# A change to a kernel

A Trainium2 kernel in raw Bass. Each change is traced through the code before it is run; then its result is given, and at the end why.

## The inputs

From the reference program:

~~~python
kernel_name = 'mk_seq_postln_d1_jaxref_r8_c4c50a'
~~~

The reference program's inputs, by name, type and shape:

~~~text
L0_attn_x: float32 [2, 1024, 256]
L0_attn_w_aq: float32 [4, 4, 256, 128]
L0_attn_w_ak: float32 [4, 256, 128]
L0_attn_w_av: float32 [4, 256, 128]
L0_attn_w_ao: float32 [4, 4, 128, 256]
L0_ffn_gate_w: float32 [256, 64]
L0_ffn_bias: float32 [64]
L0_ffn_w_gate: float32 [64, 256, 96]
L0_ffn_w_up: float32 [64, 256, 96]
L0_ffn_w_down: float32 [64, 96, 256]
L0_ffn_ws_gate: float32 [256, 96]
L0_ffn_ws_up: float32 [256, 96]
L0_ffn_ws_down: float32 [96, 256]
~~~

## The kernel

This version passes the check below. Parts that the changes do not touch are left out, as marked.

~~~python
from contextlib import ExitStack
import numpy as np
import concourse.bass as bass
from concourse import mybir
ALU = mybir.AluOpType
ACT = mybir.ActivationFunctionType
AX_X = mybir.AxisListType.X
F32 = mybir.dt.float32
F32R = mybir.dt.float32r
BF16 = mybir.dt.bfloat16
U32 = mybir.dt.uint32
P = 128
B, T, M = 2, 1024, 256
G, H, D = 4, 4, 128
NT = T // P
TILES = B * NT
MC = M // P
HD = H * D
NEG = -1e30
EPS = 1e-5
E, K, F = 64, 6, 96
EG, KG = 8, 4
SCALE = 2.5
CAP = 2 * (256 * K // E)
PAIRS = E // 2
HOMES = 28
SLOT_CUTS = (0, 2, 8, 16, PAIRS)
SLOT_CHUNKS = len(SLOT_CUTS) - 1
CHUNK_AT = {n: g for g, n in enumerate(SLOT_CUTS[:-1])}
EB = 4
TURNS = 2
TABLES = 2 * TURNS
HALF = P // 2
TOKENS = B * T
TABLE = TOKENS + P
FINAL = 8
PER_ROW = TOKENS // P // FINAL
W_AT, T_AT, ROW = M, M + E, M + E + 4
FAR = 1.0e5
ABOVE, GONE = 1e30, -3e38
SLOTS = E * HALF
UNITS = TILES * G
HEADS = UNITS * H
PTB = 3
LAG = 2
RING = 3
XB = 3
POOL_TILES = range(4, NT)
BLOCKS = ["K", "V", 0, 1, 2, 3]
SPLIT_AT = {("xt", 0): ["K"], ("qkt", 0, "K"): [0], ("qkt", 0, 0): [1, "V"], ("score", 0, 0): [2, 3]}
BLOCKS_IN_TURN = [n for names in SPLIT_AT.values() for n in names]
def blocks(u):
    return u // G % NT + 1
BETWEEN = [
    (("qkt", 1), 0, (1, 0, 0, 0)),
    (("proj", 2), 0, (2, 1, 1, 1)),
    (("qkt", 2), 0, (6, 5, 4, 4)),
    (("proj", 3), 0, (6, 6, 5, 5)),
    (("qkt", 3), 0, (8, 8, 8, 8)),
    (("xt",), 1, (6, 7, 7, 6)),
    (("proj", "K"), 1, (10, 9, 9, 9)),
    (("qkt", "K"), 1, (12, 11, 11, 11)),
    (("proj", 0), 1, (12, 11, 12, 11)),
    (("qkt", 0), 1, (13, 13, 14, 14)),
    (("proj", 1), 1, (13, 13, 14, 14)),
    (("proj", "V"), 1, (14, 12, 14, 14)),
    (("pick", 6), -2, (1, 1, 0, 0)),
    (("pick", 7), -2, (1, 1, 1, 1)),
    (("count",), -2, (2, 1, 2, 2)),
    (("place",), -2, (3, 3, 3, 3)),
    (("outproj",), -1, (6, 7, 6, 6)),
# ... lines 72 to 84 left out
AT_START = [("qkt", "K"), ("proj", 0), ("qkt", 0), ("proj", 1), ("proj", "V")]
def schedule():
    seq, waiting = [], []
    def product():
        u, j = waiting.pop(0)
        seq.append(("pv", u, j))
        if j == blocks(u) - 1:
            seq.append(("omul", u))
    def lagging(n):
        u, h = divmod(n, H)
        for j in range(-(-h * blocks(u) // H), -(-(h + 1) * blocks(u) // H)):
            seq.append(("ptrans", u, j))
            waiting.append((u, j))
            if len(waiting) > LAG:
                product()
            yield j
    def drain(below):
        while waiting and waiting[0][0] < below:
            product()
    def misc(i, at):
        out = []
        for step, ahead, heads in BETWEEN:
            tile = i + ahead
            if heads[min(i % NT, len(heads) - 1)] != at or not 0 <= tile < TILES:
                continue
            if not (ahead == 1 and tile % NT == 0 and step in AT_START):
                out.append((step[0], tile) + step[1:])
        return out
    late = H + 1
    for n in range(HEADS):
        u, h = divmod(n, H)
        i, g = divmod(u, G)
        if n % (NT * G * H) == 0:
            if i == 0:
                seq += [("xt", 0), ("proj", 0, "K")]
            seq += [("qkt", i, "K"), ("proj", i, 0)]
            if i:
                for m in range(n - late, n):
                    for _ in lagging(m):
                        pass
                drain(u)
            seq += [("qkt", i, 0), ("proj", i, 1), ("proj", i, "V")]
        seq.append(("score", u, h))
        before = n - late
        first = True
        if before >= 0 and before // (NT * G * H) == n // (NT * G * H):
            for _ in lagging(before):
                if first:
                    seq.append(("exp", u, h))
                first = False
        if first:
            seq.append(("exp", u, h))
        if (g, h) == (1, 2):
            drain(i * G)
        seq += misc(i, n % (G * H))
    p = TILES - 1
    seq += [("pick", p - 1, 6), ("pick", p - 1, 7), ("count", p - 1), ("place", p - 1)]
    for m in range(HEADS - late, HEADS):
        for _ in lagging(m):
            pass
    drain(UNITS)
    seq += [(s, p) for s in ("outproj", "norm", "x1t", "rtr")] + [("pick", p, n) for n in range(8)]
    seq += [(s, p) for s in ("count", "place", "shared", "ht", "sd")]
    return seq
def by_pool(step):
    return step[1] % NT in POOL_TILES
RINGED = ("xt", "proj", "qkt", "ptrans", "outproj", "x1t", "rtr", "ht", "count", "sd")
def ring_places(seq):
    places, n = {}, 0
    for s in seq:
        if s[0] in RINGED:
            places[s] = (n % RING, n // RING)
            n += 1
    return places
SEQ = schedule()
PLACE = ring_places(SEQ)
PT_AT = {s[1:]: n for n, s in enumerate(s for s in SEQ if s[0] == "ptrans")}
PT_ALL = len(PT_AT)
PROJ_AT = {s[1:]: n for n, s in enumerate(s for s in SEQ if s[0] == "proj")}
ROPE_AT = {k: n for n, k in enumerate(k for k in PROJ_AT if k[1] != "V")}
QKT_AT = {s[1:]: n for n, s in enumerate(s for s in SEQ if s[0] == "qkt")}
assert [s[1:] for s in SEQ if s[0] == "qkt"] == list(ROPE_AT)
def build(nc, x, w_aq, w_ak, w_av, w_ao, gate_w, bias, w_gate, w_up, w_down, ws_gate, ws_up, ws_down,
          rope_cos, rope_sin, out):
    slot_rows = nc.dram_tensor("slot_rows", (E * HALF, ROW), F32, kind="Internal").ap()
    inverses = nc.dram_tensor("inverses", (2, P * H), F32, kind="Internal").ap()
    sums = nc.dram_tensor("sums", (TABLES * TABLE, M), F32, kind="Internal").ap()
    xf = x.rearrange("b t m -> (b t) m")
    of = out.rearrange("b t m -> (b t) m")
    with ExitStack() as ctx:
        def sb(name, shape, dt, where=ctx):
            return where.enter_context(nc.sbuf_tensor(name, shape, dt))
        def sem(name):
            return ctx.enter_context(nc.semaphore(name))
        ident = sb("ident", [P, P], F32)
        ident_bf = sb("ident_bf", [P, P], BF16)
        causal_bf = sb("causal_bf", [P, P], BF16)
        before_bf = sb("before_bf", [P, P], BF16)
        ones_bf = sb("ones_bf", [P, P], BF16)
        minus_half = sb("minus_half", [P, 1], F32)
        slots_left = sb("slots_left", [P, E], F32)
        row_base = sb("row_base", [P, PAIRS], F32)
        spare = sb("spare", [P, 1], F32)
        pool_cell = sb("pool_cell", [P, 1], F32)
        dve_cell = sb("dve_cell", [P, 1], F32)
        act_cell = sb("act_cell", [P, 1], F32)
        bias_sb = sb("bias_sb", [P, E], F32)
        blank = sb("blank", [P, ROW], F32)
        token = sb("token", [P, 1], F32)
        taken = sb("taken", [P, E], BF16)
        wr_hi = sb("wr_hi", [P, MC, 256], F32R)
        wr_lo = sb("wr_lo", [P, MC, 256], F32R)
        wsd_hi = sb("wsd_hi", [F, M], F32R)
        wsd_lo = sb("wsd_lo", [F, M], F32R)
        att = ExitStack()
        w_hi = sb("w_hi", [P, 6, H, MC, D], F32R, att)
        w_lo = sb("w_lo", [P, 6, H, MC, D], F32R, att)
        kt_hi = sb("kt_hi", [P, G, T], F32R, att)
        kt_lo = sb("kt_lo", [P, G, T], F32R, att)
        qt_hi = sb("qt_hi", [P, 2, HD], F32R, att)
        qt_lo = sb("qt_lo", [P, 2, HD], F32R, att)
        probs = sb("probs", [P, 2, H, T], F32, att)
        pt = sb("pt", [P, PTB, HD], F32, att)
        v_sb = sb("v_sb", [P, NT, G * D], F32, att)
        wo = sb("wo", [P, G * H, M], F32, att)
        ot = sb("ot", [P, G, HD], F32, att)
        cos_sb = sb("cos_sb", [P, NT, D // 2], F32, att)
        sin_sb = sb("sin_sb", [P, NT, D // 2], F32, att)
        x_sb = sb("x_sb", [P, XB, M], F32, att)
        xt_hi = sb("xt_hi", [P, MC, P], F32R, att)
        xt_lo = sb("xt_lo", [P, MC, P], F32R, att)
        q_cos = sb("q_cos", [P, H, 2, D // 2], F32, att)
        q_sin = sb("q_sin", [P, H, 2, D // 2], F32, att)
        q_rot = sb("q_rot", [P, H, 2, D // 2], F32, att)
        neg_max = sb("neg_max", [P, 8], F32, att)
        row_sum = sb("row_sum", [P, 2, H], F32, att)
        inv_sum = sb("inv_sum", [P, 2, H], F32, att)
        inv_row = sb("inv_row", [P, 2, HD], F32, att)
        row = sb("row", [P, 2, ROW], F32, att)
        y_sb = sb("y_sb", [P, M], F32, att)
        stats = sb("stats", [P, 6], F32, att)
        mean_var = sb("mean_var", [P, 2], F32, att)
        var_eps = sb("var_eps", [P, 1], F32, att)
        rstd = sb("rstd", [P, 1], F32, att)
        x1t_hi = sb("x1t_hi", [P, MC, P], F32R, att)
        x1t_lo = sb("x1t_lo", [P, MC, P], F32R, att)
        sig = sb("sig", [P, E + F], F32, att)
        hid = sb("hid", [P, F], F32, att)
        ht_hi = sb("ht_hi", [F, P], F32R, att)
        ht_lo = sb("ht_lo", [F, P], F32R, att)
        z_sb = sb("z_sb", [P, M], F32, att)
        biased = sb("biased", [P, E], F32, att)
        top2 = sb("top2", [P, EG, 8], F32, att)
        group = sb("group", [P, EG + KG], F32, att)
        group_top = sb("group_top", [P, 8], F32, att)
        group_left = sb("group_left", [P, EG + KG], F32, att)
        barred = sb("barred", [P, EG], F32, att)
        open_ = sb("open_", [P, E + 8 - K], F32, att)
        top8 = sb("top8", [P, 8], F32, att)
# ... lines 244 to 274 left out
        s_ps = ctx.enter_context(nc.psum_tensor("s_ps", [P, 2, T], F32))
        o_ps = ctx.enter_context(nc.psum_tensor("o_ps", [P, 512], F32))
        ring = ctx.enter_context(nc.psum_tensor("ring", [P, RING, 512], F32))
# ... lines 278 to 308 left out
        pv_done = sem("pv_done")
        inv_ready = sem("inv_ready")
        inv_stored = sem("inv_stored")
        inv_loaded = [sem(f"inv_loaded{n}") for n in range(2)]
        o_ready = sem("o_ready")
        attn_ready = sem("attn_ready")
# ... lines 315 to 352 left out
        def score_cols(n):
            few = blocks(n // H) <= 4
            start = 512 * (n // 2 % 2) if few else 0
            return slice(start, start + blocks(n // H) * P)
        def scores_used(n):
            few = blocks(n // H) <= 4 and (n < 2 or blocks((n - 2) // H) <= 4)
            return n - 3 if few else n - 1
        GATE_UP = 2 * 2 * MC * F
        def gate_up_weights(n, e, c):
            return wexp[:, n % HOMES, 0:GATE_UP].rearrange("p (e a c f) -> p e a c f", e=2, a=2, c=MC)[:, e, :, c, :]
        def down_weights(n, e):
            return wexp[0:F, n % HOMES, GATE_UP + e * M:GATE_UP + (e + 1) * M]
        def bytes_of(*tiles):
            return sum(int(np.prod(z.shape[1:])) * 4 for z in tiles)
# ... lines 367 to 372 left out
        PASSES = ((0, 0), (0, 1), (1, 0))
        def read(eng, step):
            r, turn = PLACE[step]
            eng.wait_ge(ring_read[r], turn + 1)
        def reader(ins, step):
            ins.then_inc(ring_read[PLACE[step][0]], 1)
        def bank(step):
            return ring[:, PLACE[step][0], :]
        def wide(ap, n):
            return ap.rearrange("p (a x) -> p a x", a=1).to_broadcast([P, n, ap.shape[1]])
        def used(eng, semaphore, n):
            if n > 0:
                eng.wait_ge(semaphore, n)
        def x_bank(n):
            return s_ps[:, 0, n % 2 * 512:n % 2 * 512 + MC * P]
        def gate_bank(n):
            return s_ps[:, 1, n % 2 * 512:n % 2 * 512 + 2 * F]
        def hidden_bank(n):
            return (o_ps[0:F, 0:P], ring[0:F, 2, 0:P])[n % 2]
        def down_bank(n):
            return ring[:, n % 2, 0:M]
        def sum_rows(c):
            if c % 2 == 1:
                return fsum[:, c, 0, :]
            return (ring[:, 0, :], ring[:, 1, :], ring[:, 2, :], o_ps[:, :])[c // 2]
# ... lines 398 to 402 left out
        def _(sp):
            def load_x(i):
                sp.dma_start(x_sb[:, i % XB, :], xf[i * P:(i + 1) * P, :]).then_inc(x_loaded[i % XB], 16)
            load_x(0)
            for name in BLOCKS_IN_TURN:
                n = BLOCKS.index(name)
                src = {"K": w_ak, "V": w_av}.get(name)
                src = w_aq[name] if src is None else src
                sp.dma_start(w_raw[:, n, :].rearrange("p (h y) -> p h y", h=H),
# ... lines 412 to 429 left out
            def load_pair(n):
                k = n % HOMES
                for a, w in enumerate((w_gate, w_up)):
                    dst = wexp[:, k, 0:GATE_UP].rearrange("p (e a y) -> p e a y", e=2, a=2)[:, :, a, :]
                    sp.dma_start(dst, w[2 * n:2 * n + 2, :, :].rearrange("e (p c) f -> p e (c f)", c=MC)
                                 ).then_inc(experts_loaded[k], 16)
                sp.dma_start(wexp[0:F, k, GATE_UP:].rearrange("f (e m) -> f e m", e=2),
                             w_down[2 * n:2 * n + 2, :, :].rearrange("e f m -> f e m")
                             ).then_inc(experts_loaded[k], 16)
            def homes_in(*tiles):
                return min(bytes_of(*tiles) // bytes_of_home, HOMES)
            def blank_sums(i):
                sp.dma_start(table_rows[i * P:(i + 1) * P, 1:, :],
                             blank[:, 0:M].rearrange("p (a r) -> p a r", a=1).to_broadcast([P, TABLES - 1, M])
                             ).then_inc(experts_blank, 16)
# ... lines 445 to 448 left out
            for s in SEQ:
                if s[0] == "xt" and 1 <= s[1] < TILES - 1:
                    i = s[1] + 1
                    if i >= XB:
                        sp.wait_ge(var_ready, i - XB + 1)
                    load_x(i)
                if s[0] == "proj" and s[2] == 3:
                    sp.wait_ge(proj_ready, PROJ_AT[s[1:]] + 1)
                    blank_sums(s[1])
                if s == ("proj", TILES - 1, 3):
                    sp.wait_ge(proj_ready, len(PROJ_AT))
                    for n in range(homes_in(w_hi, w_lo)):
                        load_pair(n)
                if s == ("outproj", TILES - 1):
                    for n in range(homes_in(w_hi, w_lo), homes_in(w_hi, w_lo, kt_hi, kt_lo, qt_hi, qt_lo, probs)):
                        if n == homes_in(w_hi, w_lo):
                            sp.wait_ge(scores_ready, HEADS)
                        if n == homes_in(w_hi, w_lo, kt_hi, kt_lo, qt_hi, qt_lo):
                            sp.wait_ge(ptrans_ready, PT_ALL)
                        load_pair(n)
                if s[0] == "ptrans" and s[2] == 0:
                    u = s[1]
                    sp.wait_ge(inv_ready, u + 1)
                    sp.dma_start(inverses[u % 2, :].rearrange("(h p) -> p h", h=H), inv_sum[:, u % 2, :],
                                 allow_slow_non_contiguous=True).then_inc(inv_stored, 16)
                    sp.wait_ge(inv_stored, 16 * (u + 1))
                    used(sp, o_ready, u - 1)
                    sp.dma_start(inv_row[:, u % 2, :],
                                 inverses[u % 2:u % 2 + 1, :].to_broadcast([P, P * H])
                                 ).then_inc(inv_loaded[u % 2], 16)
                if s[0] == "sd":
                    i = s[1]
                    read(sp, s)
                    sp.dma_start(sums[i * P:(i + 1) * P, :], z_sb[:, :]).then_inc(z_stored, 16)
            sp.wait_ge(z_stored, 16 * TILES)
            sp.wait_ge(attention_left, 1)
            for g in range(2):
                sp.wait_ge(srow_loaded[g], 16)
            for n in range(homes_in(w_hi, w_lo, kt_hi, kt_lo, qt_hi, qt_lo, probs), PAIRS):
                used(sp, dn_ready, n - HOMES + 1)
                load_pair(n)
            for n in range(TURNS):
                sp.wait_ge(erow_sent[n], 16 * (PAIRS // TURNS))
            for c in range(FINAL):
                for a in range(TABLES):
                    sp.dma_start(fsum[:, c, a, :], token_rows[a][:, c, :]).then_inc(fsum_loaded[c], 16)
# ... lines 495 to 499 left out
        def _(pool):
            own = [0]
            def link(ins):
                own[0] += 1
                ins.then_inc(pool_own, 1)
                pool.wait_ge(pool_own, own[0])
            link(pool.memset(ident[:, :], 0.0))
            link(pool.affine_select(out=ident[:, :], in_=ident[:, :], compare_op=ALU.not_equal, fill=1.0, base=0,
                                    pattern=[[-1, P]], channel_multiplier=1))
            pool.memset(pool_cell[:, :], 0.0).then_inc(ident_ready, 1)
            link(pool.memset(blank[:, :], 0.0))
            pool.memset(blank[:, T_AT:T_AT + 1], FAR).then_inc(const_ready, 1)
            link(pool.tensor_copy(ident_bf[:, :], ident[:, :]))
            link(pool.memset(causal_bf[:, :], 0.0))
            link(pool.affine_select(out=causal_bf[:, :], in_=causal_bf[:, :], compare_op=ALU.is_ge, fill=NEG, base=0,
                                    pattern=[[-1, P]], channel_multiplier=1))
            link(pool.memset(before_bf[:, :], 0.0))
            link(pool.affine_select(out=before_bf[:, :], in_=before_bf[:, :], compare_op=ALU.is_ge, fill=1.0, base=0,
                                    pattern=[[-1, P]], channel_multiplier=1))
            link(pool.memset(ones_bf[:, :], 1.0))
            link(pool.memset(minus_half[:, :], -0.5))
            link(pool.memset(taken[:, :], 0.0))
            link(pool.memset(row[:, :, :], 0.0))
            link(pool.memset(group[:, :], ABOVE))
            link(pool.memset(open_[:, :], ABOVE))
            link(pool.iota(slots_left[:, :], pattern=[[-HALF, E]], base=SLOTS, channel_multiplier=0,
                           allow_small_or_imprecise_dtypes=True))
            for e in range(2):
                link(pool.iota(row_base[e * HALF:(e + 1) * HALF, :], pattern=[[0, PAIRS // TURNS], [2 * TABLE, TURNS]],
                               base=e * TABLE, channel_multiplier=0, allow_small_or_imprecise_dtypes=True))
            link(pool.iota(spare[:, :], pattern=[[0, 1]], base=TOKENS, channel_multiplier=1,
                           allow_small_or_imprecise_dtypes=True))
            pool.iota(token[:, :], pattern=[[0, 1]], base=-P, channel_multiplier=1,
                      allow_small_or_imprecise_dtypes=True).then_inc(const_ready, 1)
            for s in SEQ:
                if s[0] == "proj" and s[2] != "V":
                    n = ROPE_AT[s[1:]]
                    read(pool, s)
                    if n >= 1:
                        pool.wait_ge(qkt_ready, n)
                    if by_pool(s):
                        i = s[1] % NT
                        raw = q_cos[:, :, :, :].rearrange("p h a d -> p (h a) d")
                        link(pool.tensor_tensor(q_sin[:, :, :, :].rearrange("p h a d -> p (h a) d"), raw,
                                                wide(sin_sb[:, i, :], 2 * H), ALU.mult))
                        link(pool.tensor_tensor(raw, raw, wide(cos_sb[:, i, :], 2 * H), ALU.mult))
                    pool.tensor_tensor(q_rot[:, :, 0, :], q_cos[:, :, 0, :], q_sin[:, :, 1, :], ALU.subtract)
                    pool.tensor_tensor(q_rot[:, :, 1, :], q_cos[:, :, 1, :], q_sin[:, :, 0, :], ALU.add
                                       ).then_inc(rot_ready, 1)
                if s[0] == "outproj":
                    pool.wait_ge(var_ready, s[1] + 1)
                    pool.tensor_tensor(rstd[:, :], var_eps[:, :], minus_half[:, :], ALU.pow).then_inc(rstd_ready, 1)
                if s[0] == "place":
                    i = s[1]
# ... lines 554 to 561 left out
            pool.wait_ge(experts_blank, 16 * (TILES + 1))
            pool.wait_ge(z_stored, 16 * TILES)
            for n in range(PAIRS):
                if n in CHUNK_AT:
                    pool.wait_ge(slots_known, CHUNK_AT[n] + 1)
                pool.wait_ge(erow_ready, n + 1)
                used(pool, erow_sent[n % TURNS], 16 * (n // TURNS))
                pool.indirect_dma_start(
                    sums[:, :], bass.IndirectOffsetOnAxis(ap=goal_u[:, n:n + 1], axis=0),
                    erow[:, n % EB, :], None, bounds_check=TABLES * TABLE - 1, oob_is_err=True, compute_op=ALU.add
                ).then_inc(erow_sent[n % TURNS], 16)
            for c in range(FINAL):
                pool.wait_ge(fvar_ready, c + 1)
                pool.tensor_tensor(frs[:, c, :], fve[:, c, :], minus_half[:, :].to_broadcast([P, PER_ROW]), ALU.pow
                                   ).then_inc(frs_ready, 1)
        @block.scalar
        def _(act):
            def split(hi, raw):
                return act.activation(hi, raw, ACT.Copy)
            for s in SEQ:
                for name in SPLIT_AT.get(s, []):
                    n = BLOCKS.index(name)
                    act.wait_ge(w_loaded[n], 16)
                    split(w_hi_f[:, n, :], w_raw[:, n, :]).then_inc(whi_ready[n], 1)
                if s == ("score", 0, 0):
                    act.wait_ge(wr_loaded, 48)
                    split(wr_hi[:, :, :], raw_r).then_inc(wmisc_hi_ready, 1)
                    act.wait_ge(wsd_loaded, 16)
                    split(wsd_hi[:, :], raw_d).then_inc(wmisc_hi_ready, 1)
                kind = s[0]
                if kind == "xt":
                    act.wait_ge(xt_ready, s[1] + 1)
                    if s[1] >= 1:
                        act.wait_ge(proj_ready, 6 * s[1])
                    split(xt_hi[:, :, :], bank(s)[:, 0:MC * P].rearrange("p (c t) -> p c t", c=MC)
                          ).then_inc(xt_hi_ready, 1)
                if kind == "proj" and s[2] == "V":
                    act.wait_ge(proj_ready, PROJ_AT[s[1:]] + 1)
                    if s[1] == NT:
                        act.wait_ge(pv_done, PT_ALL // B)
                    reader(act.activation(v_sb[:, s[1] % NT, :], bank(s), ACT.Copy), s)
                if kind == "proj" and s[2] != "V" and by_pool(s):
                    n = ROPE_AT[s[1:]]
                    act.wait_ge(proj_ready, PROJ_AT[s[1:]] + 1)
                    if n >= 1:
                        act.wait_ge(rot_ready, n)
                    reader(act.activation(q_cos[:, :, :, :].rearrange("p h a d -> p (h a d)"), bank(s), ACT.Copy), s)
                if kind == "qkt":
                    i, name = s[1:]
                    act.wait_ge(qkt_ready, QKT_AT[s[1:]] + 1)
# ... lines 612 to 622 left out
                if kind == "exp":
# ... lines 624 to 629 left out
                    else:
                        act.wait_ge(ptrans_ready, PT_AT[(u - 2, blocks(u - 2) - 1)] + 1)
                        act.wait_ge(inv_ready, u - 1)
                    act.activation(probs[:, u % 2, h, 0:blocks(u) * P], s_ps[:, n % 2, score_cols(n)], ACT.Exp,
                                   bias=neg_max[:, n % 8:n % 8 + 1],
                                   accum_out=row_sum[:, u % 2, h:h + 1]).then_inc(probs_ready, 1)
                if kind == "ptrans":
                    n = PT_AT[s[1:]]
                    act.wait_ge(ptrans_ready, n + 1)
                    if n >= PTB:
                        act.wait_ge(pv_done, n - PTB + 1)
                    reader(act.activation(pt[:, n % PTB, :], bank(s), ACT.Copy), s)
                if kind == "x1t":
                    act.wait_ge(x1t_ready, s[1] + 1)
                    if s[1] >= 1:
                        act.wait_ge(rtr_ready, s[1])
                    split(x1t_hi[:, :, :], bank(s)[:, 0:MC * P].rearrange("p (c t) -> p c t", c=MC)
                          ).then_inc(x1t_hi_ready, 1)
                if kind == "rtr":
                    act.wait_ge(rtr_ready, s[1] + 1)
                    if s[1] >= 1:
                        act.wait_ge(picked, s[1])
                    act.activation(sig[:, :], bank(s)[:, 0:E + F], ACT.Exp, scale=-1.0).then_inc(exp_ready, 1)
                if kind == "ht":
                    act.wait_ge(ht_ready, s[1] + 1)
                    if s[1] >= 1:
                        act.wait_ge(sd_ready, s[1])
                    split(ht_hi[:, :], bank(s)[0:F, 0:P]).then_inc(ht_hi_ready, 1)
            act.wait_ge(attention_left, 1)
            act.activation(act_cell[:, :], minus_half[:, :], ACT.Sigmoid)
            act.wait_ge(z_stored, 16 * TILES)
            for n in range(2):
                act.wait_ge(scattered[n], 8 * K * TILES)
            for g in range(SLOT_CHUNKS):
                a, b = SLOT_CUTS[g:g + 2]
                act.dma_start(srow[:, a:b, :], slot_rows[a * P:b * P, :].rearrange("(n p) r -> p n r", p=P)
                              ).then_inc(srow_loaded[g], 16)
            def slots_in(n):
                act.wait_ge(st_ready, n + 1)
                used(act, gu_ready, n - 1)
                act.activation(sxt[:, n % 2, :, :], x_bank(n).rearrange("p (c s) -> p c s", c=MC),
                               ACT.Copy).then_inc(sxt_ready, 1)
            def gate_sig(n):
                act.wait_ge(gu_ready, n + 1)
                used(act, hid_e_ready, n - 1)
                act.activation(gsig[:, n % 2, :], gate_bank(n)[:, 0:F], ACT.Sigmoid).then_inc(gsig_ready, 1)
            def rows_out(n):
                act.wait_ge(dn_ready, n + 1)
                if n in CHUNK_AT:
                    act.wait_ge(slots_known, CHUNK_AT[n] + 1)
                used(act, erow_sent[n % TURNS], 16 * ((n - EB) // TURNS + 1))
                act.activation(erow[:, n % EB, :], down_bank(n), ACT.Copy, scale=slot_w[:, n:n + 1]
                               ).then_inc(erow_ready, 1)
# ... lines 683 to 698 left out
        def _(pe):
            def begin(step):
                r, turn = PLACE[step]
                if turn >= 1:
                    pe.wait_ge(ring_read[r], turn)
            pe.wait_ge(ident_ready, 1)
            for s in SEQ:
                kind = s[0]
                if s == ("score", 0, 0):
                    pe.wait_ge(const_ready, 2)
                if kind in RINGED:
                    begin(s)
                if kind == "xt":
                    i = s[1]
                    pe.wait_ge(x_loaded[i % XB], 16 * (i // XB + 1))
# ... lines 714 to 716 left out
                    ins.then_inc(xt_ready, 1)
                if kind == "proj":
                    i, name = s[1:]
                    n = BLOCKS.index(name)
                    read(pe, ("xt", i))
                    pe.wait_ge(wlo_ready[n], 1)
                    for c in range(MC):
# ... lines 724 to 726 left out
                    ins.then_inc(proj_ready, 1)
                if kind == "qkt":
                    pe.wait_ge(rot_ready, QKT_AT[s[1:]] + 1)
                    for h in range(H):
                        ins = pe.transpose(bank(s)[:, h * P:(h + 1) * P],
                                           q_rot[:, h, :, :].rearrange("p a d -> p (a d)"), ident[:, :])
                    ins.then_inc(qkt_ready, 1)
                if kind == "score":
                    u, h = s[1:]
                    (i, g), n = divmod(u, G), u * H + h
                    read(pe, ("qkt", i, g))
                    if h == 0:
                        read(pe, ("qkt", i, "K"))
                    heads_done = scores_used(n)
                    if heads_done > 0:
# ... lines 742 to 745 left out
                    for a in range(0, width, 512):
# ... lines 747 to 751 left out
                        if last:
                            ins = pe.matmul(s_ps[:, n % 2, c + e - P:c + e], ident_bf[:, :], causal_bf[:, :],
                                            start=False, stop=True)
                    ins.then_inc(scores_ready, 1)
                if kind == "ptrans":
# ... lines 757 to 762 left out
                if kind == "pv":
# ... lines 764 to 766 left out
                    if g == 0 and j == blocks(u) - 1:
                        read(pe, ("proj", i, "V"))
                    if j == 0 and u >= 1:
                        pe.wait_ge(o_ready, u)
# ... lines 771 to 800 left out
                if kind == "count":
                    pe.wait_ge(chose_ready, s[1] + 1)
                    pe.matmul(bank(s)[:, 0:E], before_bf[:, :], chose[:, :], start=True, stop=False)
                    pe.matmul(bank(s)[:, 0:E], ones_bf[:, :], taken[:, :], start=False, stop=True
                              ).then_inc(count_ready, 1)
                if kind == "sd":
# ... lines 807 to 812 left out
            def slots_t(n):
                if n in CHUNK_AT:
                    pe.wait_ge(srow_loaded[CHUNK_AT[n]], 16)
                used(pe, sxt_ready, n - 1)
                xc = srow[:, n, 0:M].rearrange("t (p c) -> t c p", c=MC)
                for c in range(MC):
                    ins = pe.transpose(x_bank(n)[:, c * P:(c + 1) * P], xc[:, c, :], ident[:, :])
                ins.then_inc(st_ready, 1)
            def gate_up(n):
                pe.wait_ge(experts_loaded[n % HOMES], 48 * (n // HOMES + 1))
                pe.wait_ge(sxt_ready, n + 1)
                used(pe, hid_e_ready, n - 1)
                for e in range(2):
                    half = slice(e * HALF, (e + 1) * HALF)
                    for c in range(MC):
                        ins = pe.matmul(gate_bank(n)[half, :], sxt[:, n % 2, c, half], gate_up_weights(n, e, c),
                                        start=(c == 0), stop=(c == MC - 1))
                ins.then_inc(gu_ready, 1)
            def hidden_t(n):
                pe.wait_ge(hid_e_ready, n + 1)
                used(pe, hid_t_ready, n - 1)
                pe.transpose(hidden_bank(n), hid_e[:, n % 2, :], ident[:, :]).then_inc(htr_ready, 1)
            def down(n):
                pe.wait_ge(hid_t_ready, n + 1)
                used(pe, erow_ready, n - 1)
                for e in range(2):
                    half = slice(e * HALF, (e + 1) * HALF)
                    ins = pe.matmul(down_bank(n)[half, :], hid_t[:, n % 2, half], down_weights(n, e),
                                    start=True, stop=True)
                ins.then_inc(dn_ready, 1)
            for n in range(PAIRS + 2):
# ... lines 844 to 857 left out
                for a in range(TABLES):
                    ins = pe.matmul(sum_rows(c), ident[:, :], fsum[:, c, a, :], start=(a == 0), stop=(a == TABLES - 1))
                ins.then_inc(fsum_added, 1)
        @block.vector
        def _(dve):
            def low(lo, raw, hi):
                return dve.tensor_tensor(lo, raw, hi.bitcast(F32), ALU.subtract)
            links = [0]
            def later(ins):
                links[0] += 1
                ins.then_inc(dve_own, 1)
            def settled():
                dve.wait_ge(dve_own, links[0])
            def after(ins):
                later(ins)
                settled()
            def each(ap, n):
                return ap.rearrange("p (x a) -> p x a", a=1).to_broadcast([P, ap.shape[1], n])
            dve.wait_ge(const_ready, 2)
            for s in SEQ:
                for name in SPLIT_AT.get(s, []):
                    n = BLOCKS.index(name)
                    dve.wait_ge(whi_ready[n], 1)
                    low(w_lo_f[:, n, :], w_raw[:, n, :], w_hi_f[:, n, :]).then_inc(wlo_ready[n], 1)
                if s == ("score", 0, 0):
                    dve.wait_ge(wmisc_hi_ready, 2)
                    low(wr_lo[:, :, :], raw_r, wr_hi[:, :, :]).then_inc(wmisc_lo_ready, 1)
                    low(wsd_lo[:, :], raw_d, wsd_hi[:, :]).then_inc(wmisc_lo_ready, 1)
                    dve.wait_ge(wmisc_lo_ready, 2)
                kind = s[0]
                if kind == "xt":
                    dve.wait_ge(xt_hi_ready, s[1] + 1)
                    reader(low(xt_lo[:, :, :], bank(s)[:, 0:MC * P].rearrange("p (c t) -> p c t", c=MC),
                               xt_hi[:, :, :]), s)
                if kind == "proj" and s[2] != "V" and not by_pool(s):
                    i, n = s[1], ROPE_AT[s[1:]]
                    dve.wait_ge(proj_ready, PROJ_AT[s[1:]] + 1)
                    if n >= 1:
                        dve.wait_ge(rot_ready, n)
                    if n == 0:
                        dve.wait_ge(table_loaded, 32)
                    src = bank(s).rearrange("p (x d) -> p x d", d=D // 2)
                    dve.tensor_tensor(q_cos[:, :, :, :].rearrange("p h a d -> p (h a) d"), src,
                                      wide(cos_sb[:, i % NT, :], 2 * H), ALU.mult)
                    reader(dve.tensor_tensor(q_sin[:, :, :, :].rearrange("p h a d -> p (h a) d"), src,
                                             wide(sin_sb[:, i % NT, :], 2 * H), ALU.mult), s)
                if kind == "qkt":
                    i, name = s[1:]
                    dve.wait_ge(qk_hi_ready, QKT_AT[s[1:]] + 1)
                    if name == "K":
                        kt_cols = slice(i % NT * P, (i % NT + 1) * P)
                        reader(low(kt_lo[:, :, kt_cols], bank(s).rearrange("p (g t) -> p g t", g=G),
                                   kt_hi[:, :, kt_cols]), s)
                    else:
                        u = i * G + name
                        reader(low(qt_lo[:, u % 2, :], bank(s), qt_hi[:, u % 2, :]), s)
                if kind == "score":
                    u, h = s[1:]
                    n = u * H + h
                    dve.wait_ge(scores_ready, n + 1)
                    dve.tensor_reduce(neg_max[:, n % 8:n % 8 + 1], s_ps[:, n % 2, score_cols(n)], AX_X, ALU.max,
                                      negate=True).then_inc(max_ready, 1)
                if kind == "ptrans" and s[2] == 0:
                    u = s[1]
                    dve.wait_ge(probs_ready, H * (u + 1))
                    used(dve, inv_stored, 16 * (u - 1))
                    dve.reciprocal(inv_sum[:, u % 2, :], row_sum[:, u % 2, :]).then_inc(inv_ready, 1)
                if kind == "omul":
                    u = s[1]
                    i, g = divmod(u, G)
                    dve.wait_ge(inv_loaded[u % 2], 16 * (u // 2 + 1))
                    dve.wait_ge(pv_done, PT_AT[(u, blocks(u) - 1)] + 1)
                    if i >= 1:
                        dve.wait_ge(attn_ready, i)
                    dve.tensor_tensor(ot[:, g, :], o_ps[:, :], inv_row[:, u % 2, :], ALU.mult).then_inc(o_ready, 1)
                if kind == "outproj":
                    i = s[1]
                    dve.wait_ge(attn_ready, i + 1)
                    reader(dve.tensor_tensor(y_sb[:, :], bank(s)[:, 0:M], x_sb[:, i % XB, :], ALU.add), s)
                    read(dve, s)
                    after(dve.bn_stats(stats[:, :], y_sb[:, :]))
                    after(dve.bn_aggr(mean_var[:, :], stats[:, :]))
                    dve.tensor_scalar(var_eps[:, :], mean_var[:, 1:2], EPS, None, ALU.add).then_inc(var_ready, 1)
                if kind == "norm":
                    i = s[1]
                    dve.wait_ge(rstd_ready, i + 1)
                    if i >= 2:
                        dve.wait_ge(scattered[i % 2], 16 * K * (i // 2))
                    dve.tensor_scalar(row[:, i % 2, 0:M], y_sb[:, :], mean_var[:, 0:1], rstd[:, 0:1],
                                      ALU.subtract, ALU.mult).then_inc(x1_ready, 1)
                    after(dve.tensor_scalar(token[:, :], token[:, :], float(P), None, ALU.add))
                    dve.tensor_copy(row[:, i % 2, T_AT:T_AT + 1], token[:, :])
                if kind == "x1t":
# ... lines 951 to 953 left out
                if kind == "rtr":
                    dve.wait_ge(exp_ready, s[1] + 1)
                    if s[1] >= 1:
                        dve.wait_ge(ht_ready, s[1])
                    after(dve.tensor_scalar(sig[:, :], sig[:, :], 1.0, None, ALU.add))
                    later(dve.reciprocal(sig[:, 0:E], sig[:, 0:E]))
                if kind == "shared":
                    rtr = ("rtr", s[1])
                    after(dve.reciprocal(sig[:, E:], sig[:, E:]))
                    after(dve.tensor_tensor(hid[:, :], bank(rtr)[:, E:E + F], sig[:, E:], ALU.mult))
                    reader(dve.tensor_tensor(hid[:, :], bank(rtr)[:, E + F:E + 2 * F], hid[:, :], ALU.mult), rtr)
                if kind == "pick":
                    i, part = s[1:]
                    settled()
                if kind == "pick" and part == 0:
                    if i == 0:
                        dve.wait_ge(bias_loaded, 16)
                    after(dve.tensor_tensor(biased[:, :], sig[:, 0:E], bias_sb[:, :], ALU.add))
                    for n in range(EG - 1):
                        dve.max(top2[:, n, :], biased[:, n * 8:(n + 1) * 8])
                    later(dve.max(top2[:, EG - 1, :], biased[:, E - 8:]))
                if kind == "pick" and part == 1:
                    after(dve.tensor_tensor(group[:, 0:EG], top2[:, :, 0], top2[:, :, 1], ALU.add))
                    later(dve.max(group_top[:, :], group[:, :]))
                if kind == "pick" and part == 2:
# ... lines 979 to 985 left out
                if kind == "pick" and part == 5:
                    after(dve.max(top8[:, :], open_[:, :]))
                    later(dve.match_replace(left[:, :], top8[:, :], open_[:, :], GONE))
                if kind == "pick" and part == 6:
# ... lines 990 to 994 left out
                if kind == "pick" and part == 7:
                    dve.scalar_tensor_tensor(chose_s[:, :], left[:, 0:E], GONE, sig[:, 0:E], ALU.is_equal, ALU.mult
                                             ).then_inc(picked, 1)
                    dve.wait_ge(picked, i + 1)
                    after(dve.tensor_reduce(top_sum[:, :], chose_s[:, :], AX_X, ALU.add))
                    after(dve.reciprocal(top_inv[:, :], top_sum[:, :]))
                    dve.tensor_scalar(row[:, i % 2, W_AT:W_AT + E], chose_s[:, :], top_inv[:, 0:1], SCALE,
                                      ALU.mult, ALU.mult)
# ... lines 1003 to 1015 left out
                if kind == "place":
                    i = s[1]
                    read(dve, ("count", i))
                    with nc.allow_low_precision("at most one a tile"):
                        dve.tensor_tensor(taken[:, :], taken[:, :], chose[:, :], ALU.add)
                    after(dve.tensor_tensor(ahead[:, :], ahead[:, :], fits[:, :], ALU.mult))
                    after(dve.max(slot8[:, :], ahead[:, :]))
                    dve.tensor_scalar(slot_u[:, i % 2, :], slot8[:, :], -1.0, float(SLOTS), ALU.mult, ALU.add
                                      ).then_inc(placed, 1)
# ... lines 1025 to 1027 left out
            def step(ins):
                links[0] += 1
                ins.then_inc(exp_own, 1)
                dve.wait_ge(exp_own, links[0])
            def slots_of(g):
                a, b = SLOT_CUTS[g:g + 2]
                flat = srow[:, :, :].rearrange("p n r -> p (n r)")
                dve.wait_ge(srow_loaded[g], 16)
                for e in range(2):
                    half, first = slice(e * HALF, (e + 1) * HALF), a * ROW + W_AT + 2 * a + e
                    dve.tensor_copy(slot_w[half, a:b], flat[half, first:first + (b - a - 1) * (ROW + 2) + 1:ROW + 2])
                step(dve.scalar_tensor_tensor(goal_u[:, a:b], srow[:, a:b, T_AT], spare[:, 0:1], row_base[:, a:b],
                                              ALU.min, ALU.add))
                dve.tensor_copy(dve_cell[:, :], spare[:, :]).then_inc(slots_known, 1)
            def gated(n):
                dve.wait_ge(gsig_ready, n + 1)
                used(dve, htr_ready, n - 1)
                step(dve.tensor_tensor(gact[:, n % 2, :], gate_bank(n)[:, 0:F], gsig[:, n % 2, :], ALU.mult))
                dve.tensor_tensor(hid_e[:, n % 2, :], gate_bank(n)[:, F:], gact[:, n % 2, :], ALU.mult
                                  ).then_inc(hid_e_ready, 1)
            def hidden_in(n):
                dve.wait_ge(htr_ready, n + 1)
                used(dve, dn_ready, n - 1)
                dve.tensor_copy(hid_t[:, n % 2, :], hidden_bank(n)).then_inc(hid_t_ready, 1)
            for n in range(PAIRS + 1):
# ... lines 1053 to 1059 left out
            def add(ins):
                links[0] += 1
                ins.then_inc(fin_own, 1)
                dve.wait_ge(fin_own, links[0])
            def shift(c):
                dve.wait_ge(frs_ready, c + 1)
                dve.scalar_tensor_tensor(nmr[:, c, :], fmv[:, c, :, 0], -1.0, frs[:, c, :], ALU.mult, ALU.mult
                                         ).then_inc(nmr_ready, 1)
            def spread(c):
                for r in range(PER_ROW):
                    ins = dve.bn_stats(fstats[:, r, :], sum_rows(c)[:, r * M:(r + 1) * M])
                add(ins)
                for r in range(PER_ROW):
                    ins = dve.bn_aggr(fmv[:, c, r, :], fstats[:, r, :])
                add(ins)
                dve.tensor_scalar(fve[:, c, :], fmv[:, c, :, 1], EPS, None, ALU.add).then_inc(fvar_ready, 1)
# ... lines 1076 to 1086 left out
_INS = ["L0_attn_x", "L0_attn_w_aq", "L0_attn_w_ak", "L0_attn_w_av", "L0_attn_w_ao", "L0_ffn_gate_w", "L0_ffn_bias",
        "L0_ffn_w_gate", "L0_ffn_w_up", "L0_ffn_w_down", "L0_ffn_ws_gate", "L0_ffn_ws_up", "L0_ffn_ws_down"]
def rope_tables():
    half = D // 2
    freqs = np.power(10000.0, -np.arange(half) / half).astype(np.float32)
    angles = (np.arange(T, dtype=np.float32)[:, None] * freqs[None, :]).astype(np.float64)
    scale = float(D) ** -0.25
    return (np.cos(angles) * scale).astype(np.float32), (np.sin(angles) * scale).astype(np.float32)
def kernel(**inputs):
# ... lines 1096 to 1101 left out
    for name, a in [(n, np.ascontiguousarray(inputs[n])) for n in _INS] + [("rope_cos", cos), ("rope_sin", sin)]:
        arrays[f"in_{name}_dram"] = a
        args.append(nc.dram_tensor(f"in_{name}_dram", a.shape, _mybir.dt.from_np(a.dtype), kind="ExternalInput").ap())
    args.append(nc.dram_tensor("out_0_dram", (B, T, M), F32, kind="ExternalOutput").ap())
# ... lines 1106 to 1109 left out
~~~

## The check

Each version is built for the chip and then run in the instruction-level simulator with its race detector on. The run must end, and the outputs must be finite and agree with the reference within bounds. A version can fail by a data race, a semaphore race, a deadlock, NaN or inf, wrong values, a read of memory that it has not written, or a refusal by the build. The simulator fills memory that was never written with NaN and refuses most reads of bytes that still belong to an earlier tile.

## Change 1, to the kernel above

~~~diff
--- before.py
+++ after.py
@@ -47,8 +47,11 @@
 XB = 3
 POOL_TILES = range(4, NT)
 BLOCKS = ["K", "V", 0, 1, 2, 3]
-SPLIT_AT = {("xt", 0): ["K"], ("qkt", 0, "K"): [0], ("qkt", 0, 0): [1, "V"], ("score", 0, 0): [2, 3]}
-BLOCKS_IN_TURN = [n for names in SPLIT_AT.values() for n in names]
+HIGH_AT = {("xt", 0): ["K"], ("proj", 0, "K"): [0], ("proj", 0, 0): [1], ("qkt", 0, "K"): ["V", 2, 3]}
+LOW_AT = {("xt", 0): ["K"], ("proj", 0, "K"): [0], ("proj", 0, 0): [1], ("qkt", 0, "K"): ["V"], ("proj", 0, 1): [2],
+          ("score", 0, 0): [3]}
+MISC_AT = ("score", 0, 2)
+BLOCKS_IN_TURN = [n for names in HIGH_AT.values() for n in names]
 def blocks(u):
     return u // G % NT + 1
 BETWEEN = [
@@ -116,14 +119,15 @@
         i, g = divmod(u, G)
         if n % (NT * G * H) == 0:
             if i == 0:
-                seq += [("xt", 0), ("proj", 0, "K")]
-            seq += [("qkt", i, "K"), ("proj", i, 0)]
+                seq += [("xt", 0), ("proj", 0, "K"), ("proj", 0, 0), ("qkt", 0, "K"), ("proj", 0, 1), ("qkt", 0, 0),
+                        ("proj", 0, "V")]
             if i:
+                seq += [("qkt", i, "K"), ("proj", i, 0)]
                 for m in range(n - late, n):
                     for _ in lagging(m):
                         pass
                 drain(u)
-            seq += [("qkt", i, 0), ("proj", i, 1), ("proj", i, "V")]
+                seq += [("qkt", i, 0), ("proj", i, 1), ("proj", i, "V")]
         seq.append(("score", u, h))
         before = n - late
         first = True
@@ -187,7 +191,6 @@
         spare = sb("spare", [P, 1], F32)
         pool_cell = sb("pool_cell", [P, 1], F32)
         dve_cell = sb("dve_cell", [P, 1], F32)
-        act_cell = sb("act_cell", [P, 1], F32)
         bias_sb = sb("bias_sb", [P, E], F32)
         blank = sb("blank", [P, ROW], F32)
         token = sb("token", [P, 1], F32)
@@ -218,8 +221,9 @@
         q_rot = sb("q_rot", [P, H, 2, D // 2], F32, att)
         neg_max = sb("neg_max", [P, 8], F32, att)
         row_sum = sb("row_sum", [P, 2, H], F32, att)
-        inv_sum = sb("inv_sum", [P, 2, H], F32, att)
+        inv_sum = sb("inv_sum", [P, 2, 32], F32, att)
         inv_row = sb("inv_row", [P, 2, HD], F32, att)
+        inv_t = sb("inv_t", [P, 2, 32], F32, att)
         row = sb("row", [P, 2, ROW], F32, att)
         y_sb = sb("y_sb", [P, M], F32, att)
         stats = sb("stats", [P, 6], F32, att)
@@ -469,9 +473,11 @@
                 if s[0] == "ptrans" and s[2] == 0:
                     u = s[1]
                     sp.wait_ge(inv_ready, u + 1)
-                    sp.dma_start(inverses[u % 2, :].rearrange("(h p) -> p h", h=H), inv_sum[:, u % 2, :],
-                                 allow_slow_non_contiguous=True).then_inc(inv_stored, 16)
-                    sp.wait_ge(inv_stored, 16 * (u + 1))
+                    used(sp, inv_loaded[u % 2], 16 * (u // 2))
+                    for a in range(P // 32):
+                        sp.dma_start(inverses[u % 2, :].rearrange("(h a q) -> a h q", h=H, q=32)[a, :, :],
+                                     inv_t[32 * a:32 * a + H, u % 2, :]).then_inc(inv_stored, 16)
+                    sp.wait_ge(inv_stored, 64 * (u + 1))
                     used(sp, o_ready, u - 1)
                     sp.dma_start(inv_row[:, u % 2, :],
                                  inverses[u % 2:u % 2 + 1, :].to_broadcast([P, P * H])
@@ -520,6 +526,7 @@
             link(pool.memset(minus_half[:, :], -0.5))
             link(pool.memset(taken[:, :], 0.0))
             link(pool.memset(row[:, :, :], 0.0))
+            link(pool.memset(inv_sum[:, :, :], 1.0))
             link(pool.memset(group[:, :], ABOVE))
             link(pool.memset(open_[:, :], ABOVE))
             link(pool.iota(slots_left[:, :], pattern=[[-HALF, E]], base=SLOTS, channel_multiplier=0,
@@ -579,11 +586,11 @@
             def split(hi, raw):
                 return act.activation(hi, raw, ACT.Copy)
             for s in SEQ:
-                for name in SPLIT_AT.get(s, []):
+                for name in HIGH_AT.get(s, []):
                     n = BLOCKS.index(name)
                     act.wait_ge(w_loaded[n], 16)
                     split(w_hi_f[:, n, :], w_raw[:, n, :]).then_inc(whi_ready[n], 1)
-                if s == ("score", 0, 0):
+                if s == MISC_AT:
                     act.wait_ge(wr_loaded, 48)
                     split(wr_hi[:, :, :], raw_r).then_inc(wmisc_hi_ready, 1)
                     act.wait_ge(wsd_loaded, 16)
@@ -656,7 +663,6 @@
                         act.wait_ge(sd_ready, s[1])
                     split(ht_hi[:, :], bank(s)[0:F, 0:P]).then_inc(ht_hi_ready, 1)
             act.wait_ge(attention_left, 1)
-            act.activation(act_cell[:, :], minus_half[:, :], ACT.Sigmoid)
             act.wait_ge(z_stored, 16 * TILES)
             for n in range(2):
                 act.wait_ge(scattered[n], 8 * K * TILES)
@@ -875,11 +881,11 @@
                 return ap.rearrange("p (x a) -> p x a", a=1).to_broadcast([P, ap.shape[1], n])
             dve.wait_ge(const_ready, 2)
             for s in SEQ:
-                for name in SPLIT_AT.get(s, []):
+                for name in LOW_AT.get(s, []):
                     n = BLOCKS.index(name)
                     dve.wait_ge(whi_ready[n], 1)
                     low(w_lo_f[:, n, :], w_raw[:, n, :], w_hi_f[:, n, :]).then_inc(wlo_ready[n], 1)
-                if s == ("score", 0, 0):
+                if s == MISC_AT:
                     dve.wait_ge(wmisc_hi_ready, 2)
                     low(wr_lo[:, :, :], raw_r, wr_hi[:, :, :]).then_inc(wmisc_lo_ready, 1)
                     low(wsd_lo[:, :], raw_d, wsd_hi[:, :]).then_inc(wmisc_lo_ready, 1)
@@ -920,8 +926,9 @@
                 if kind == "ptrans" and s[2] == 0:
                     u = s[1]
                     dve.wait_ge(probs_ready, H * (u + 1))
-                    used(dve, inv_stored, 16 * (u - 1))
-                    dve.reciprocal(inv_sum[:, u % 2, :], row_sum[:, u % 2, :]).then_inc(inv_ready, 1)
+                    used(dve, inv_stored, 64 * (u - 1))
+                    after(dve.reciprocal(inv_sum[:, u % 2, 0:H], row_sum[:, u % 2, :]))
+                    dve.transpose(inv_t[:, u % 2, :], inv_sum[:, u % 2, :]).then_inc(inv_ready, 1)
                 if kind == "omul":
                     u = s[1]
                     i, g = divmod(u, G)
~~~

### Trace

1. The hunks in order.
- Tables: `SPLIT_AT` becomes `HIGH_AT` (ACT) and `LOW_AT` (DVE); `MISC_AT` is new; the weight load order stays K, 0, 1, V, 2, 3.
- `schedule`: tile 0 opens with xt, proj K, proj 0, qkt K, proj 1, qkt 0, proj V. Touches `ring` banks, `ring_read`, `q_cos`, `q_sin`, `q_rot`, `rot_ready`, `qkt_ready`.
- `act_cell` is removed.
- `inv_sum` widens to [P, 2, 32]; `inv_t` is new.
- SP: four DMAs from `inv_t` to `inverses`; `inv_stored` counts 64 a unit; a new wait on `inv_loaded`.
- Pool: memset of `inv_sum` to 1.0.
- ACT: `HIGH_AT`, `MISC_AT`; the Sigmoid into `act_cell` is removed.
- DVE: `LOW_AT`, `MISC_AT`; reciprocal, then `dve.transpose` into `inv_t`.

2. Ring places of the new opening, (bank, turn): xt (0,0), proj K (1,0), proj 0 (2,0), qkt K (0,1), proj 1 (1,1), qkt 0 (2,1), proj V (0,2). Rope order is K, 0, 1 for both proj and qkt, so the assert holds. Does the order close a cycle? PE's proj 0 needs `wlo_ready` of block 0, which DVE makes at step ("proj", 0, "K") after `whi_ready`, which ACT makes at the same step after `w_loaded` only. DVE's rope n=1 waits `rot_ready` 1; pool's n=0 needs `ring_read[1]` 1 alone. Pool's n=1 waits `qkt_ready` 1; PE's qkt K needs `ring_read[0]` 1 and `rot_ready` 1, both available. DVE's rope n=2 waits `rot_ready` 2, which pool gives after qkt K. PE's qkt 0 needs `ring_read[2]` 1 and `rot_ready` 2. Proj V needs `ring_read[0]` 2, from DVE's qkt K step, which stands before DVE's proj 1. Every wait points to an earlier step of `SEQ`.

3. Data hazards of the opening. `q_cos`/`q_sin` are rewritten after `dve.wait_ge(rot_ready, n)`; `q_rot` after `pool.wait_ge(qkt_ready, n)`. Both are keyed by rope index and survive the reorder. Bank 0 in turn 1: PE's `begin` waits for DVE's `reader`, which itself followed `xt_hi_ready`, so ACT's read is finished as well. Each block appears once in `HIGH_AT` and once in `LOW_AT`, the low step never before the high one: 2 is high at qkt K and low at proj 1, 3 is low at ("score", 0, 0). Proj 2 and proj 3 come after heads 2 and 6. `pe.wait_ge(wlo_ready[n], 1)` guards each use.

4. Do the later splits of blocks 2 and 3 or `MISC_AT` meet a reuse of the raw staging memory? The definitions of `w_raw`, `raw_r` and `raw_d` are left out, as are ACT's exp waits for u < 2 and the PE waits on `wmisc_lo_ready`. From the printed lines: ("score", 0, 2) occurs once in `SEQ`, ACT's splits wait only on DMA semaphores, and DVE ends its block with `dve.wait_ge(wmisc_lo_ready, 2)`. The move shifts the raw reads two heads later on both ACT and DVE: ACT's now follow exp of heads 0 and 1. DVE's low of block 3 stays at ("score", 0, 0), and block 2 moves earlier. The misc shift remains an open point that the printed lines cannot decide.

5. `inv_sum` and the transpose. Columns 4 to 31 are written by the linked pool memset, which completes before the `iota` that raises `const_ready` to 2; DVE begins with `dve.wait_ge(const_ready, 2)`. The reciprocal writes columns 0 to 3 and `after(...)` puts a semaphore wait before the transpose, as the Trainium skill, "VectorE: DVE Perf Modes", demands for a same-engine read after write. That page also gives the DVE transpose as SBUF to SBUF in independent 32×32 blocks; [128, 32] is four such blocks, one input, partition 0 start. Result: `inv_t[32a + c, r] = inv_sum[32a + r, c]`. The next write of `inv_sum[:, u % 2]` comes two units later on DVE, behind `used(dve, inv_stored, 64 * (u - 1))`, and those stores waited on `inv_ready` of that transpose.

6. Layout. The DMA reads partitions 32a to 32a+3, 32 floats each: row h, column q is the inverse of token 32a+q, head h. The destination "(h a q)" has index h·128 + 32a + q, equal to the old "(h p)" index h·128 + p. The four DMAs write disjoint ranges of shape [4, 32] that together cover 512 elements. The values in `inv_row` are unchanged.

7. `inv_stored` on SP. Unit 0: four DMAs, wait 64. Unit 1: issued only after that wait, wait 128. Unit 63: wait 4096. At each SP wait the value is the sum of everything issued, so only full completion meets it.

8. `inv_stored` on DVE, a different engine from the issuer. Unit 0, 1: no wait. Unit 2: wait 64, stores of unit 0. Could unit 1's increments fill that count? Unit 1's DMAs are issued after SP saw 64, so 64 is met by unit 0's four alone. Unit 10: wait 576 = 64·9, units 0 to 8, and `inv_t[:, 0]` was last read by unit 8. Unit 63: 3968, units 0 to 61. Each value is a boundary that SP itself waits on before issuing more; the Trainium skill, "DMA: Bandwidth & Descriptors", warns of counts that a later in-flight DMA can fill. This wait also orders the transpose's write of `inv_t` after the DMA reads.

9. `inverses[u % 2]` rewrite against the broadcast load of unit u−2. New line: `used(sp, inv_loaded[u % 2], 16 * (u // 2))`. Unit 2 waits 16 on `inv_loaded[0]`, unit 0's load; unit 3 waits 16 on `inv_loaded[1]`; unit 63 waits 496, the 31 loads of units 1 to 61. All were issued earlier by SP, and the load of unit u is issued later, so the count is exact and cannot block for ever. The load of `inv_row` still follows `inv_stored` and `used(sp, o_ready, u - 1)`.

10. Space. Per partition `inv_sum` grows from 32 to 256 bytes, `inv_t` adds 256, `act_cell` returns 4: about 476 bytes. The total cannot be formed with allocations left out. `homes_in` counts `w_hi` through `probs`, which are allocated before the grown tiles. The offsets of post-attention tensors that overlay `att` are in omitted lines.

11. Removed Sigmoid. It carried no semaphore and no wait; `act.wait_ge(attention_left, 1)` stays. The Trainium skill, "ScalarE: Activation LUTs", says the back end places a table load before each activation that needs one, so `gate_sig` gets its set. No printed line names `act_cell` any more.

12. Weighing. No printed line yields a certain fault. Possible ones, in order of meeting: an SBUF overflow from 476 extra bytes or a refusal of the transpose at build; a race on raw staging memory from `MISC_AT`, undecidable from the printed code. The riskiest new access is the transpose's write of `inv_t` against the four stores of unit u−2, closed by `used(dve, inv_stored, 64 * (u - 1))`. The version is expected to pass.

Verdict before the run: it passes the check (chance of passing: 76 in 100).

### Result

The version passed the check. It also gave the right result on a Trainium2 chip.

## Why change 1 passed

A near version failed with a data race:

~~~text
RaceCondition: Single-core race (core 0)
WRITE(inverses) without proper synchronization with prior op READ(inverses) that updates inv_loaded0 to 16, but this WRITE only waited on inv_loaded0 >= 0. Both are SDMA packets (numbered per (queue, engine) ring, over the whole run, in the order their producers registered them): prior is packets on HWDGE queue of SP (qSPDynamicHW) engines 0,1,2,3,4,5,6,7,8,9,10,11,12,13,14,15 (#22 on engine 0); current is packets on HWDGE queue of SP (qSPDynamicHW) engines 0,1,2,3 (#30 on engine 0): the two DMAs spray these bytes over their engines differently (or the simulator does not know which engine move [cut]
[cut]
~~~

From that version to this one:

~~~diff
--- before.py
+++ after.py
@@ -474,4 +474,5 @@
                     u = s[1]
                     sp.wait_ge(inv_ready, u + 1)
+                    used(sp, inv_loaded[u % 2], 16 * (u // 2))
                     for a in range(P // 32):
                         sp.dma_start(inverses[u % 2, :].rearrange("(h a q) -> a h q", h=H, q=32)[a, :, :],
~~~

The weakest place is the rewrite of `inverses[u % 2, :]`. Unit u stores into the row that the broadcast load of unit u−2 read. Both are SP DMAs. The Trainium skill, "DMA: Bandwidth & Descriptors", states that nothing orders DMAs across the 16 engines and that only a wait on the completion semaphore does.

The line that keeps it right is `used(sp, inv_loaded[u % 2], 16 * (u // 2))`, ahead of the four stores. Unit 2 waits for 16, and unit 63 waits for 496.

The near version lacks only this line. Its message names a WRITE of `inverses` on engines 0 to 3 against a READ on all 16 engines that raises `inv_loaded0` to 16, with the write waiting on 0. This is likely unit 2's store against unit 0's load; four engines fit the four rows of `inv_t[32 * a:32 * a + H, u % 2, :]`. The other guard, `used(sp, o_ready, u - 1)`, stands after the stores.

The kernel before the change also lacked this wait and passed. Its store spanned 128 partitions, hence likely the same 16 engines as the load. Whether the near version goes wrong on a chip is not run.

The trace in hindsight. Step 9 decided it: it paired the rewrite of `inverses` with the load of unit u−2, and its counts 16, 16 and 496 hold. No step's conclusion is found false. Step 12 ranked the `inv_t` write as the riskiest access; the near run points to the `inverses` rewrite instead, and dropping the `inv_stored` wait on DVE is not run. Steps 4 and 10 rested on left-out lines, and step 2's "Every wait points to an earlier step" covered printed waits only and is too broad: `read(pool, s)` at a proj step waits for DVE's `reader` of that same step, which still closes no cycle. The pass settles the open doubts for this check: the 476 extra bytes fit, the build accepts `dve.transpose`, and `MISC_AT` raises no race on the raw staging memory.

To carry over. When a change reshapes or splits a DMA that rewrites a DRAM scratch slot, find the earlier DMA that reads that slot and check that the issuing engine waits for its full completion count before the first new store. Sharing the SP queue does not order the two when they spray these bytes over their engines differently.
